# A change to a kernel

A Trainium2 kernel in Tile. Each change is traced through the code before it is run; then its result is given, and at the end why.

## The inputs

From the reference program:

~~~python
kernel_name = 'mk_recurrent_d2_jaxref_r8_4f5700'
~~~

The reference program's inputs, by name, type and shape:

~~~text
L0_attn_x: float32 [16, 256, 128]
L0_attn_Wq: float32 [128, 512]
L0_attn_Wk: float32 [128, 512]
L0_attn_Wv: float32 [128, 128]
L0_attn_Wg: float32 [128, 128]
L0_attn_Wgk1: float32 [128, 16]
L0_attn_Wgk2: float32 [16, 512]
L0_attn_bgk2: float32 [512]
L0_attn_Wo: float32 [128, 128]
L0_attn_gnw: float32 [32]
L0_ffn_Wg: float32 [8, 128]
L0_ffn_W1: float32 [8, 512, 128]
L0_ffn_b1: float32 [8, 512]
L0_ffn_Wo: float32 [128, 256]
L0_ffn_bo: float32 [128]
L1_attn_w_qkv: float32 [128, 384]
L1_attn_w_proj: float32 [128, 128]
L1_ffn_router_w: float32 [16, 128]
L1_ffn_router_bias: float32 [16]
L1_ffn_bank_mag: float32 [16, 128, 256]
L1_ffn_bank_freq: float32 [16, 128, 256]
L1_ffn_bank_phase: float32 [16, 256]
L1_ffn_bank_down: float32 [16, 256, 128]
L1_ffn_norm_w: float32 [128]
~~~

## The kernel

This version passes the check below. Parts that the changes do not touch are left out, as marked.

~~~python
import itertools
import math
from contextlib import ExitStack
import concourse.bass as bass
import concourse.tile as tile
from concourse import mybir
from concourse._compat import with_exitstack
from concourse.masks import make_causal_mask, make_identity, make_lower_triangular, make_upper_triangular
F32 = mybir.dt.float32
I32 = mybir.dt.int32
BF16 = mybir.dt.bfloat16
AF = mybir.ActivationFunctionType
ALU = mybir.AluOpType
AX = mybir.AxisListType
PSUM = bass.MemoryType.PSUM
P = 128
D = 128
SEQ = 256
CH = 64
BT = 512
NTL = BT // P
NSQ = BT // SEQ
GH, DK, DV = 4, 128, 32
LOW = 16
E0, H0 = 8, 256
AH, AD = 16, 8
E1, H1 = 16, 256
CPB = 8
NCH1 = E1 * H1 // P
NT32 = 4096 // P
SLT = (2 * 4096 + E1 * (P - 1)) // P
WROW = 2 * H1 + 2 * D + 2
AHEAD = 12
NEG = -3.0e38
INV2PI = 1.0 / (2.0 * math.pi)
TWOPI = 6.283185
MAGIC = 12582912.0
LN_EXP = "natural_log_exp_and_others"
TRIG = "silu_and_others"
def bc(ap, shape):
    return ap.to_broadcast(shape)
def ib(ap, n):
    s = list(ap.shape)
    return ap.unsqueeze(len(s)).to_broadcast(s + [n])
@with_exitstack
def two_layer_kernel(
    ctx: ExitStack,
    tc: tile.TileContext,
# ... lines 49 to 52 left out
):
    nc = tc.nc
    NT = x.shape[0]
    NB = NT // BT
    cst = ctx.enter_context(tc.tile_pool(name="cst", bufs=1, side="left"))
    xv = x.rearrange("(b t p) d -> b p t d", p=P, t=NTL)
    ov = out.rearrange("(b t p) d -> b p t d", p=P, t=NTL)
    xs = [cst.tile([P, NTL, D], F32, tag=f"x{b}", name=f"x{b}") for b in range(NB)]
    nc.sync.dma_start(xs[0], xv[0])
    c0 = ctx.enter_context(ExitStack())
    keep = c0.enter_context(tc.tile_pool(name="keep", bufs=1, side="right"))
    wp = c0.enter_context(tc.tile_pool(name="wl0", bufs=1, side="right"))
    sb_wq = wp.tile([P, GH * DK], F32, name="sb_wq")
    sb_wk = wp.tile([P, GH * DK], F32, name="sb_wk")
    sb_wvg = wp.tile([P, 2 * D], F32, name="sb_wvg")
    sb_wgk1 = wp.tile([P, LOW], F32, name="sb_wgk1")
    sb_wgk2 = wp.tile([LOW + 1, GH * DK], F32, name="sb_wgk2")
    sb_wo = wp.tile([P, D], F32, name="sb_wo")
    sb_gnw = wp.tile([P, DV], F32, name="sb_gnw")
    sb_wg0 = wp.tile([P, E0], F32, name="sb_wg0")
    sb_w1 = wp.tile([P, E0, 2 * H0], F32, name="sb_w1")
    sb_b1 = wp.tile([P, E0, 4], F32, name="sb_b1")
    sb_wo0 = wp.tile([P, H0 // P, D], F32, name="sb_wo0")
    sb_bo = wp.tile([P, D], F32, name="sb_bo")
    nc.scalar.dma_start(sb_wgk1, wgk1)
    nc.scalar.dma_start(sb_wgk2, wgk2b)
    nc.scalar.dma_start(sb_wvg, wvg)
    nc.scalar.dma_start(sb_wg0, wg0)
    nc.sync.dma_start(sb_wk, wk)
    nc.sync.dma_start(sb_wq, wq)
    nc.scalar.dma_start(sb_wo, wo)
    nc.gpsimd.dma_start(sb_gnw, gnw.partition_broadcast(P))
    for b in range(1, NB):
        nc.sync.dma_start(xs[b], xv[b])
    nc.sync.dma_start(sb_w1[:, 0:4, :], w1[:, 0:4, :])
    nc.sync.dma_start(sb_w1[:, 4:8, :], w1[:, 4:8, :])
    nc.sync.dma_start(sb_b1, b1)
    nc.sync.dma_start(sb_wo0, wo0.rearrange("(c p) d -> p c d", p=P))
    nc.gpsimd.dma_start(sb_bo, bo.partition_broadcast(P))
    ident = cst.tile([P, P], F32, name="ident")
    make_identity(nc, ident)
    upper = cst.tile([P, P], F32, name="upper")
    make_upper_triangular(nc, upper, val=1.0 / 16.0, diag=True)
    nc.gpsimd.memset(upper[0:CH, CH:P], 0.0)
    lower = cst.tile([P, P], F32, name="lower")
    make_lower_triangular(nc, lower, val=1.0 / 16.0, diag=False)
    nc.gpsimd.memset(lower[CH:P, 0:CH], 0.0)
    causal = cst.tile([P, P], F32, name="causal")
    make_causal_mask(nc, causal, mask_val=NEG)
    mhalf = cst.tile([P, 16], F32, name="mhalf")
    nc.gpsimd.memset(mhalf, -0.5)
    rev = cst.tile([P, 16], F32, name="rev")
    nc.gpsimd.iota(rev, pattern=[[-1, 16]], base=16, channel_multiplier=0, allow_small_or_imprecise_dtypes=True)
    hmask = cst.tile([P, 4], F32, name="hmask")
    nc.vector.tensor_reduce(
        hmask, ident.rearrange("p (r j d) -> p j r d", r=4, j=4), AX.XY, ALU.add
    )
    def rsqrt_(pool, out_, var, mul, eps, tag):
        n = out_.free_size()
        t = pool.tile([P, n], F32, tag=tag, name=tag)
        nc.gpsimd.tensor_scalar(t, var, mul, eps, ALU.mult, ALU.add)
        nc.gpsimd.tensor_tensor(out_, t, mhalf[:, :n], ALU.pow)
    def layernorm_T(pool, ps, xb, xnT, xn=None):
        mv = pool.tile([P, NTL, 2], F32, tag="mv", name="mv")
        for t in range(NTL):
            st = pool.tile([P, 6], F32, tag="st", name="st")
            nc.vector.bn_stats(st, xb[:, t, :])
            nc.vector.bn_aggr(mv[:, t, :], st)
        rs = pool.tile([P, NTL], F32, tag="rs", name="rs")
        rsqrt_(pool, rs, mv[:, :, 1], 1.0, 1e-5, "lnv")
        if xn is None:
            xn = pool.tile([P, NTL, D], F32, tag="xn", name="xn")
        pt = ps.tile([P, NTL, P], F32, tag="ps", name="pt")
        for t in range(NTL):
            nc.vector.tensor_scalar(
                xn[:, t, :], xb[:, t, :], mv[:, t, 0:1], rs[:, t : t + 1], ALU.subtract, ALU.mult
            )
            nc.tensor.transpose(pt[:, t, :], xn[:, t, :], ident)
        nc.scalar.copy(xnT, pt.rearrange("p t k -> p (t k)"))
    def top_one(pool, s, ne, oh, m, tag):
        nc.vector.tensor_reduce(m, s, AX.X, ALU.max)
        cand = pool.tile([P, NTL, ne], F32, tag=tag + "c", name=tag + "c")
        nc.vector.tensor_tensor(cand, s, ib(m, ne), ALU.is_equal)
        nc.vector.tensor_tensor(
            cand, cand, bc(rev[:, 16 - ne : 16].unsqueeze(1), [P, NTL, ne]), ALU.mult
        )
        cm = pool.tile([P, NTL], F32, tag=tag + "m", name=tag + "m")
        nc.vector.tensor_reduce(cm, cand, AX.X, ALU.max)
        nc.vector.tensor_tensor(oh, cand, ib(cm, ne), ALU.is_equal)
    def combine_two(pool, comb, oh1, oh2, w1_, w2_, ne, tag):
        tmp = pool.tile([P, NTL, ne], F32, tag=tag, name=tag)
        nc.vector.tensor_tensor(comb, oh1, ib(w1_, ne), ALU.mult)
        nc.vector.tensor_tensor(tmp, oh2, ib(w2_, ne), ALU.mult)
        nc.vector.tensor_tensor(comb, comb, tmp, ALU.add)
    l0 = []
    with ExitStack() as cg:
        big = cg.enter_context(tc.tile_pool(name="gbig", bufs=2, side="right"))
        wk_ = cg.enter_context(tc.tile_pool(name="gwk", bufs=2, side="right"))
        ps = cg.enter_context(tc.tile_pool(name="gps", bufs=6, space=PSUM))
        pa = cg.enter_context(tc.tile_pool(name="gpa", bufs=2, space=PSUM))
        a_bufs = []
        for i in range(2):
            a_sb = big.tile([P, GH, P], F32, tag=f"a{i}", name=f"a{i}", bufs=1)
            nc.gpsimd.memset(a_sb, 0.0)
            a_bufs.append(a_sb)
        nc.scalar.preload_act_table_set(LN_EXP)
        for b in range(NB):
            xnT = keep.tile([P, BT], F32, tag=f"xnT{b}", name=f"xnT{b}")
            s_sb = keep.tile([P, NTL, D], F32, tag=f"s{b}", name=f"s{b}")
            comb = keep.tile([P, NTL, E0], F32, tag=f"comb{b}", name=f"comb{b}")
            l0.append((xnT, s_sb, comb))
            layernorm_T(wk_, ps, xs[b], xnT)
            lowT = wk_.tile([LOW + 1, BT], F32, tag="lowT", name="lowT")
            nc.gpsimd.memset(lowT, 1.0)
            p_low = ps.tile([P, BT], F32, tag="ps", name="p_low")
            nc.tensor.matmul(p_low[:LOW, :], sb_wgk1, xnT, start=True, stop=True)
            nc.scalar.copy(lowT[0:LOW, :], p_low[:LOW, :])
            gk = big.tile([P, NTL, GH * DK], F32, tag="gk", name="gk")
            for t in range(NTL):
                pz = ps.tile([P, BT], F32, tag="ps", name="pz")
                nc.tensor.matmul(pz, lowT[:, t * P : (t + 1) * P], sb_wgk2, start=True, stop=True)
                sp = wk_.tile([P, BT], F32, tag="tmp", name="sp", bufs=4)
                nc.scalar.activation(sp, pz, AF.Abs)
                nc.scalar.activation(sp, sp, AF.Exp, scale=-1.0)
                nc.scalar.activation(sp, sp, AF.Ln, bias=1.0)
                nc.vector.scalar_tensor_tensor(gk[:, t, :], pz, 0.0, sp, ALU.min, ALU.subtract)
            v = wk_.tile([P, NTL, D], F32, tag="v", name="v")
            gt = wk_.tile([P, NTL * GH, DV], F32, tag="gt", name="gt")
            sg = wk_.tile([P, NTL * GH, DV], F32, tag="sg", name="sg")
            gtv = gt.rearrange("p (t h) v -> p t (h v)", t=NTL)
            for u in range(NTL // 2):
                pvg = ps.tile([P, 2, 2 * D], F32, tag="ps", name="pvg")
                for k in range(2):
                    t = 2 * u + k
                    nc.tensor.matmul(pvg[:, k, :], xnT[:, t * P : (t + 1) * P], sb_wvg, start=True, stop=True)
                nc.vector.tensor_copy(v[:, 2 * u : 2 * u + 2, :], pvg[:, :, 0:D])
                nc.scalar.copy(gtv[:, 2 * u : 2 * u + 2, :], pvg[:, :, D : 2 * D])
            nc.scalar.activation(sg, gt, AF.Exp, scale=-1.0)
            nc.vector.tensor_scalar(sg, sg, 1.0, None, ALU.add)
            nc.vector.reciprocal(sg, sg)
            nc.gpsimd.tensor_tensor(sg, sg, gt, ALU.mult)
            nc.gpsimd.tensor_tensor(sg, sg, bc(sb_gnw.unsqueeze(1), [P, NTL * GH, DV]), ALU.mult)
            plg = ps.tile([P, NTL, E0], F32, tag="ps", name="plg")
            for t in range(NTL):
                nc.tensor.matmul(plg[:, t, :], xnT[:, t * P : (t + 1) * P], sb_wg0, start=True, stop=True)
            sc = wk_.tile([P, NTL, E0], F32, tag="sc", name="sc")
            mx = wk_.tile([P, NTL], F32, tag="mx", name="mx")
            nc.vector.tensor_reduce(mx, plg, AX.X, ALU.max)
            nc.vector.tensor_tensor(sc, plg, ib(mx, E0), ALU.subtract)
            nc.scalar.activation(sc, sc, AF.Exp)
            sm = wk_.tile([P, NTL], F32, tag="sm", name="sm")
            nc.vector.tensor_reduce(sm, sc, AX.X, ALU.add)
            nc.vector.reciprocal(sm, sm)
            nc.vector.tensor_tensor(sc, sc, ib(sm, E0), ALU.mult)
            oh1 = wk_.tile([P, NTL, E0], F32, tag="oh1", name="oh1")
            oh2 = wk_.tile([P, NTL, E0], F32, tag="oh2", name="oh2")
            tv1 = wk_.tile([P, NTL], F32, tag="tv1", name="tv1")
            tv2 = wk_.tile([P, NTL], F32, tag="tv2", name="tv2")
# ... lines 211 to 213 left out
            den = wk_.tile([P, NTL], F32, tag="den", name="den")
            nc.vector.tensor_tensor(den, tv1, tv2, ALU.add)
            nc.vector.tensor_scalar(den, den, 1e-9, None, ALU.add)
            nc.vector.reciprocal(den, den)
            nc.vector.tensor_tensor(tv1, tv1, den, ALU.mult)
            nc.vector.tensor_tensor(tv2, tv2, den, ALU.mult)
            combine_two(wk_, comb, oh1, oh2, tv1, tv2, E0, "cmb")
            kg = big.tile([P, NTL, GH * DK], F32, tag="kg", name="kg")
            for t in range(NTL):
                pd = ps.tile([P, GH * DK], F32, tag="ps", name="pd")
                nc.tensor.matmul(pd, lower, gk[:, t, :], start=True, stop=True)
                nc.scalar.activation(kg[:, t, :], pd, AF.Exp)
                pk = ps.tile([P, GH * DK], F32, tag="ps", name="pk")
                nc.tensor.matmul(pk, xnT[:, t * P : (t + 1) * P], sb_wk, start=True, stop=True)
                nc.vector.tensor_tensor(kg[:, t, :], pk, kg[:, t, :], ALU.mult)
            qg = big.tile([P, GH, BT], F32, tag="qg", name="qg")
            ki = big.tile([P, GH, BT], F32, tag="ki", name="ki")
            gl = wk_.tile([P, GH, BT // CH], F32, tag="gl", name="gl")
            for h in range(GH):
                hs = slice(h * DK, (h + 1) * DK)
                pg = ps.tile([P, BT], F32, tag="ps", name="pg")
                for t in range(NTL):
                    nc.tensor.matmul(pg[:, t * P : (t + 1) * P], gk[:, t, hs], upper, start=True, stop=True)
                nc.scalar.activation(qg[:, h, :], pg, AF.Exp)
                nc.scalar.activation(ki[:, h, :], pg, AF.Exp, scale=-1.0)
                nc.vector.tensor_copy(gl[:, h, :], qg[:, h, CH - 1 : BT : CH])
                pq = ps.tile([P, BT], F32, tag="ps", name="pq")
                nc.tensor.matmul(pq, sb_wq[:, hs], xnT, start=True, stop=True)
                nc.vector.scalar_tensor_tensor(qg[:, h, :], pq, DK**-0.5, qg[:, h, :], ALU.mult, ALU.mult)
                pk = ps.tile([P, BT], F32, tag="ps", name="pk2")
                nc.tensor.matmul(pk, sb_wk[:, hs], xnT, start=True, stop=True)
                nc.vector.tensor_tensor(ki[:, h, :], pk, ki[:, h, :], ALU.mult)
            states = [None]
            for c in range(SEQ // CH - 1):
                pds = ps.tile([P, NSQ, GH, DV], F32, tag="ps", name="pds")
                for s in range(NSQ):
                    t = s * (SEQ // P) + c // 2
                    r = slice((c % 2) * CH, (c % 2 + 1) * CH)
                    for h in range(GH):
                        nc.tensor.matmul(
                            pds[:, s, h, :], kg[r, t, h * DK : (h + 1) * DK], v[r, t, h * DV : (h + 1) * DV],
                            start=True, stop=True,
                        )
                st = wk_.tile([P, NSQ, GH, DV], F32, tag=f"S{c}", name=f"S{c}")
                if c == 0:
                    nc.vector.tensor_copy(st, pds)
                else:
                    glv = gl.rearrange("p h (s c) -> p s h c", s=NSQ)[:, :, :, c]
                    nc.vector.tensor_tensor(st, states[-1], ib(glv, DV), ALU.mult)
                    nc.vector.tensor_tensor(st, st, pds, ALU.add)
                states.append(st)
            po = pa.tile([P, NTL, GH, DV], F32, tag="po", name="po")
            for t in range(NTL):
                s, ck = t // (SEQ // P), 2 * (t % (SEQ // P))
                pA = ps.tile([P, GH, P], F32, tag="ps", name="pA")
                for h in range(GH):
                    nc.tensor.matmul(
                        pA[:, h, :], ki[:, h, t * P : (t + 1) * P], qg[:, h, t * P : (t + 1) * P],
                        start=True, stop=True,
                    )
                a_sb = a_bufs[t % 2]
                nc.vector.copy_predicated(a_sb, bc(upper.bitcast(I32).unsqueeze(1), [P, GH, P]), pA)
                for h in range(GH):
                    nc.tensor.matmul(
                        po[:, t, h, :], a_sb[:, h, :], v[:, t, h * DV : (h + 1) * DV],
                        start=True, stop=False, skip_group_check=True,
                    )
                    for k in range(2):
                        st = states[ck + k]
                        if st is None:
                            continue
                        lo = t * P + k * CH
                        nc.tensor.matmul(
                            po[k * CH : (k + 1) * CH, t, h, :], qg[:, h, lo : lo + CH], st[:, s, h, :],
                            start=False, stop=True, skip_group_check=True,
                        )
            sq = wk_.tile([P, NTL * GH, DV], F32, tag="tmp", name="sq", bufs=4)
            pov = po.rearrange("p t h v -> p (t h) v")
            nc.scalar.activation(sq, pov, AF.Square)
            ss = wk_.tile([P, NTL * GH], F32, tag="ss", name="ss")
            nc.vector.tensor_reduce(ss, sq, AX.X, ALU.add)
            rs = wk_.tile([P, NTL * GH], F32, tag="rso", name="rso")
            rsqrt_(wk_, rs, ss, 1.0 / DV, 1e-5, "rsv")
            y = wk_.tile([P, NTL * GH, DV], F32, tag="y", name="y")
            nc.vector.tensor_tensor(y, pov, ib(rs, DV), ALU.mult)
            nc.vector.tensor_tensor(y, y, sg, ALU.mult)
            yf = y.rearrange("p (t h) v -> p t (h v)", t=NTL)
            pt = ps.tile([P, NTL, P], F32, tag="ps", name="pyt")
            for t in range(NTL):
                nc.tensor.transpose(pt[:, t, :], yf[:, t, :], ident)
            yT = wk_.tile([P, NTL, P], F32, tag="yT", name="yT")
            nc.scalar.copy(yT, pt)
            p_s = ps.tile([P, NTL, D], F32, tag="ps", name="p_s")
            for t in range(NTL):
                nc.tensor.matmul(p_s[:, t, :], yT[:, t, :], sb_wo, start=True, stop=True)
            nc.scalar.copy(s_sb, p_s)
    w1p = ctx.enter_context(tc.tile_pool(name="wl1", bufs=1, side="left"))
    sb_wqkv = w1p.tile([P, 3 * D], F32, name="sb_wqkv")
    sb_wproj = w1p.tile([P, D], F32, name="sb_wproj")
    sb_wr = w1p.tile([P, E1], F32, name="sb_wr")
    sb_br = w1p.tile([P, E1], F32, name="sb_br")
    sb_nw = w1p.tile([P, D], F32, name="sb_nw")
# ... lines 316 to 323 left out
    dram = ctx.enter_context(tc.tile_pool(name="dram", bufs=1, space=bass.MemoryType.DRAM))
    xsd = dram.tile([SLT * P, D], F32, name="xsd")
    osd = dram.tile([SLT * P, D], F32, name="osd")
    bank = dram.tile([E1, P, WROW], F32, name="bank")
# ... lines 328 to 333 left out
    zero = w1p.tile([P, D], F32, name="zero")
    nc.gpsimd.memset(zero, 0.0)
    nc.sync.dma_start(xsd.rearrange("(j p) d -> p j d", p=P), bc(zero.unsqueeze(1), [P, SLT, D]))
    with ExitStack() as cf:
        wk_ = cf.enter_context(tc.tile_pool(name="fwk", bufs=2, side="right"))
        ps = cf.enter_context(tc.tile_pool(name="fps", bufs=5, space=PSUM))
        pp = cf.enter_context(tc.tile_pool(name="fpp", bufs=3, space=PSUM))
        EG = 2
        for b in range(NB):
            xnT, s_sb, comb = l0[b]
            csum = wk_.tile([P, NTL], F32, tag="csum", name="csum")
            nc.vector.tensor_reduce(csum, comb, AX.X, ALU.add)
            acc = wk_.tile([P, NTL, D], F32, tag="acc", name="acc")
            for t in range(NTL):
                nc.vector.tensor_scalar(acc[:, t, :], sb_bo, csum[:, t : t + 1], None, ALU.mult)
            for e0 in range(0, E0, EG):
                gts = []
                for e in range(e0, e0 + EG):
                    for c in range(2):
                        pb = ps.tile([P, BT], F32, tag="ps", name="pb")
# ... lines 354 to 356 left out
                        sb = wk_.tile([P, BT], F32, tag="sgb", name="sgb", bufs=4)
                        nc.scalar.activation(sb, pb, AF.Sigmoid, bias=sb_b1[:, e, 2 + c : 3 + c])
                        p_a = ps.tile([P, BT], F32, tag="ps", name="p_a")
                        nc.tensor.matmul(p_a, sb_w1[:, e, c * P : (c + 1) * P], xnT, start=True, stop=True)
                        gT = wk_.tile([P, BT], F32, tag="gT", name="gT", bufs=12)
# ... lines 362 to 365 left out
                for u in range(NTL // 2):
                    pe = pp.tile([P, 2, EG, D], F32, tag="pe", name="pe")
# ... lines 368 to 382 left out
            sl = wk_.tile([P, NTL, D], F32, tag="sl", name="sl")
# ... lines 384 to 388 left out
    scale = 1.0 / math.sqrt(AD)
    rp = ctx.enter_context(tc.tile_pool(name="route", bufs=1))
    wgt = rp.tile([P, 2, NT32], F32, name="wgt")
    dst = [rp.tile([P, NT32], I32, name=f"dst{c}") for c in range(2)]
    emap = rp.tile([1, SLT], I32, name="emap")
    with ExitStack() as c1:
        kp = c1.enter_context(tc.tile_pool(name="l1keep", bufs=1))
        xnTs = [kp.tile([P, BT], F32, name=f"xnT1{b}") for b in range(NB)]
        xns = [kp.tile([P, NTL, D], F32, name=f"xn1{b}") for b in range(NB)]
        s_sbs = xns
        sb_wqk = []
        for name, c0_ in (("q", 0), ("k", D)):
            wa = kp.tile([P, 4, 32], F32, name=f"w{name}a")
            wb = kp.tile([P, 4, 32], F32, name=f"w{name}b")
# ... lines 403 to 409 left out
        mrow = kp.tile([P, 4], F32, name="mrow")
# ... lines 411 to 413 left out
        qmask = kp.tile([P, 4], F32, name="qmask")
        nc.vector.tensor_tensor(qmask[:, 0:3], hmask[:, 0:3], mrow[:, 0:3], ALU.add)
        nc.vector.tensor_tensor(qmask[:, 3:4], hmask[:, 0:1], mrow[:, 3:4], ALU.add)
        identb = kp.tile([P, P], BF16, name="identb")
        nc.vector.tensor_copy(identb, ident)
        ident2 = kp.tile([P, 2, P], F32, name="ident2")
        for i in range(2):
            nc.vector.tensor_copy(ident2[:, i, :], ident)
        mq = kp.tile([P, 4, P], BF16, name="mq")
        nc.vector.tensor_copy(mq, bc(causal.unsqueeze(1), [P, 4, P]))
        causT = kp.tile([P, P], F32, name="causT")
        make_lower_triangular(nc, causT, val=NEG, diag=False)
        mk = kp.tile([P, 4, P], BF16, name="mk")
        nc.vector.tensor_copy(mk, bc(causT.unsqueeze(1), [P, 4, P]))
        negms, vas, vbs = [], [], []
        for i in range(3):
            ng = kp.tile([P, 4, 32], F32, name=f"negm{i}")
            nc.vector.memset(ng, 0.0)
            negms.append(ng)
        for i in range(2):
            va = kp.tile([P, NTL, 4, 32], F32, name=f"va{i}")
            vb = kp.tile([P, NTL, 4, 32], F32, name=f"vb{i}")
# ... lines 436 to 440 left out
        wk_ = cr.enter_context(tc.tile_pool(name="rwk", bufs=2))
        ps = cr.enter_context(tc.tile_pool(name="rps", bufs=4, space=PSUM))
        rt = cr.enter_context(tc.tile_pool(name="rt", bufs=1))
        ups = rt.tile([P, P], F32, name="ups")
        make_upper_triangular(nc, ups, val=1.0, diag=False)
        ones = rt.tile([P, P], F32, name="ones")
        nc.gpsimd.memset(ones, 1.0)
        iot = rt.tile([1, SLT], F32, name="iot")
        nc.gpsimd.iota(iot, pattern=[[1, SLT]], base=0, channel_multiplier=0, allow_small_or_imprecise_dtypes=True)
        oh1 = rt.tile([P, NT32, E1], F32, name="oh1a")
        oh2 = rt.tile([P, NT32, E1], F32, name="oh2a")
        cm = rt.tile([P, NT32 + 1, E1], F32, name="cm")
        nc.vector.memset(cm[:, 0, :], 0.0)
        def route(b):
# ... lines 455 to 457 left out
            plg = ps.tile([P, NTL, E1], F32, tag="ps", name="plg1")
            for t in range(NTL):
                nc.tensor.matmul(plg[:, t, :], xnT[:, t * P : (t + 1) * P], sb_wr, start=True, stop=True)
            sc = wk_.tile([P, NTL, E1], F32, tag="sc", name="sc1")
            nc.vector.tensor_tensor(sc, plg, bc(sb_br.unsqueeze(1), [P, NTL, E1]), ALU.add)
            tv1 = wk_.tile([P, NTL], F32, tag="tv1", name="tv11")
            tv2 = wk_.tile([P, NTL], F32, tag="tv2", name="tv21")
# ... lines 465 to 473 left out
            mask = wk_.tile([P, NTL, E1], F32, tag="mask", name="mask")
# ... lines 475 to 478 left out
        def dispatch():
            pc = ps.tile([P, E1], F32, tag="ps", name="pc")
            nc.tensor.matmul(pc, ones, cm[:, NT32, :], start=True, stop=True)
            nt = wk_.tile([P, E1], F32, tag="nt", name="nt")
            nc.vector.tensor_scalar(nt, pc, 63.5, 1.0 / P, ALU.add, ALU.mult)
            nc.vector.tensor_scalar(nt, nt, MAGIC, MAGIC, ALU.add, ALU.subtract)
            inc = wk_.tile([P, E1], F32, tag="inc", name="inc")
            nc.vector.tensor_tensor_scan(inc, ones[:, :E1], nt, 0.0, ALU.mult, ALU.add)
            base = wk_.tile([P, E1], F32, tag="base", name="base")
            nc.vector.tensor_tensor(base, inc, nt, ALU.subtract)
            nc.vector.tensor_scalar(base, base, float(P), None, ALU.mult)
            msk = wk_.tile([P, NT32, E1], F32, tag="y", name="msk")
            nc.vector.tensor_tensor(msk, oh1, oh2, ALU.add)
            rk = ps.tile([P, NT32, E1], F32, tag="ps", name="rk")
            nc.tensor.matmul(rk, ups, msk, start=True, stop=False)
            nc.tensor.matmul(rk, ones, cm[:, 0:NT32, :], start=False, stop=True)
            slot = wk_.tile([P, NT32, E1], F32, tag="y", name="slot")
            nc.vector.tensor_tensor(slot, rk, bc(base.unsqueeze(1), [P, NT32, E1]), ALU.add)
            for c, oh in enumerate((oh1, oh2)):
                pick = wk_.tile([P, NT32, E1], F32, tag="yT", name="pick")
                nc.vector.tensor_tensor(pick, slot, oh, ALU.mult)
                dsf = wk_.tile([P, NT32], F32, tag="dsf", name="dsf")
                nc.vector.tensor_reduce(dsf, pick, AX.X, ALU.add)
                nc.vector.tensor_copy(dst[c], dsf)
            ge = wk_.tile([1, SLT, E1], F32, tag="km", name="ge")
# ... lines 504 to 506 left out
            em = wk_.tile([1, SLT], F32, tag="em", name="em")
# ... lines 508 to 521 left out
        def attention():
            NQ = NT32
            kept, qms, prs, yxs, ys = {}, {}, {}, {}, {}
            def setup(b):
                xnT = xnTs[b]
                qT, kT = [], []
                for i, (wq_, wk__) in enumerate(((wqA, wkA), (wqB, wkB))):
                    pq = ps.tile([P, BT], F32, tag="ps", name="pq1")
                    nc.tensor.matmul(pq, wq_, xnT, start=True, stop=True)
                    q_ = wk_.tile([P, BT], F32, tag=f"qT{i}", name=f"qT{i}")
                    nc.vector.tensor_copy(q_, pq)
                    pk = ps.tile([P, BT], F32, tag="ps", name="pk1")
                    nc.tensor.matmul(pk, wk__, xnT, start=True, stop=True)
                    k_ = wk_.tile([P, BT], F32, tag=f"kT{i}", name=f"kT{i}")
# ... lines 536 to 538 left out
                km = wk_.tile([P, 3, BT], F32, tag="km", name="km")
                for j in range(3):
                    nc.vector.tensor_scalar(km[:, j, :], kT[0], hmask[:, j : j + 1], None, ALU.mult)
                pv = ps.tile([P, NTL, D], F32, tag="ps", name="pv1")
# ... lines 543 to 552 left out
            def maxima(i):
# ... lines 554 to 558 left out
                for u in range(2 + 2 * qi):
                    S = pS.tile([P, 2, 4, P], F32, tag="S", name="Sq")
# ... lines 561 to 581 left out
            def queries(i):
# ... lines 583 to 585 left out
                pq = ps.tile([P, 2, P], F32, tag="ps", name="pqm")
# ... lines 587 to 589 left out
                qm = wk_.tile([P, 4, P], F32, tag="qm", name="qm")
# ... lines 591 to 595 left out
            def probabilities(i):
# ... lines 597 to 600 left out
                for kt in range(qi + 1):
                    pr = wk_.tile([P, 4, 4, P], F32, tag="pr", name="pr", bufs=3)
# ... lines 603 to 605 left out
                    for u in range(2):
                        S = pS.tile([P, 2, 4, P], F32, tag="S", name="Sk")
# ... lines 608 to 619 left out
            def weighted(i):
# ... lines 621 to 623 left out
                yx = pp.tile([P, 4, P], F32, tag="yx", name="yx")
# ... lines 625 to 633 left out
                yt = wk_.tile([P, 4, P], F32, tag="yt", name="yt")
                nc.vector.tensor_copy(yt, yx)
                yxs[i] = yt
            def normed(i):
                b, t = i // NTL, i % NTL
                yt = yxs.pop(i)
                pt = ps.tile([P, 4, P], F32, tag="ps", name="pyt1")
# ... lines 641 to 643 left out
                rec = wk_.tile([P, 4, 4], F32, tag="rec", name="rec")
                nc.vector.reciprocal(rec[:, 0:3, :], pt4[:, 0:3, :, 24])
                nc.vector.reciprocal(rec[:, 3, :], pt4[:, 3, :, 0])
                if t == 0:
                    ys[b] = wk_.tile([P, NTL, 4, 4, AD], F32, tag="y", name="y1", bufs=1)
# ... lines 649 to 653 left out
                if t == NTL - 1:
                    yf = ys.pop(b).rearrange("p t j s d -> p t (j s d)")
                    pt = ps.tile([P, NTL, P], F32, tag="ps", name="pyT1")
                    for t_ in range(NTL):
                        nc.tensor.transpose(pt[:, t_, :], yf[:, t_, :], ident)
                    yT = wk_.tile([P, NTL, P], F32, tag="yT", name="yT1", bufs=1)
                    nc.scalar.copy(yT, pt)
                    p_s = ps.tile([P, NTL, D], F32, tag="ps", name="p_s1")
# ... lines 662 to 679 left out
        def experts(tiles, regs, other, steps):
            nc.scalar.preload_act_table_set(LN_EXP)
            xg = hp.tile([P, len(tiles), D], F32, tag="xg", name="xg")
            j0 = tiles[0]
            got = nc.sync.dma_start(xg, xsd[j0 * P : (j0 + len(tiles)) * P, :].rearrange("(j p) d -> p j d", p=P))
            for put in puts:
                tc.add_manual_dep(
# ... lines 687 to 691 left out
            for i0 in range(0, len(tiles), 4):
                n4 = min(4, len(tiles) - i0)
                pt = pf_.tile([P, 4, P], F32, tag="pf", name="pxt")
                for i in range(n4):
                    nc.tensor.transpose(pt[:, i, :], xg[:, i0 + i, :], ident)
                xgT = hp.tile([P, 4, P], F32, tag="xgT", name="xgT", bufs=3)
                nc.scalar.copy(xgT[:, 0:n4, :], pt[:, 0:n4, :])
                xgTs.append(xgT)
            for i, j in enumerate(tiles):
                wt = hp.tile([P, WROW], F32, tag="wt", name="wt", bufs=CPB + 2)
# ... lines 702 to 706 left out
            for i0 in range(0, len(tiles), 2):
                n2 = min(2, len(tiles) - i0)
                pf = pf_.tile([P, 4, P], F32, tag="pf", name="pf")
# ... lines 710 to 714 left out
                z = hp.tile([P, 4, P], F32, tag="z", name="z", bufs=2)
# ... lines 716 to 720 left out
                v = hp.tile([P, 4, P], F32, tag="v", name="vt", bufs=CPB // 2 + 1)
# ... lines 722 to 732 left out
            for i0 in range(0, len(tiles), 2):
                n = 2 * min(2, len(tiles) - i0)
                pm = pf_.tile([P, 4, P], F32, tag="pf", name="pm")
# ... lines 736 to 741 left out
                th = hp.tile([P, 4, P], F32, tag="th", name="th", bufs=CPB // 2 + 1)
# ... lines 743 to 749 left out
            og = hp.tile([P, len(tiles), D], F32, tag="og", name="og", bufs=1)
            for i0 in range(0, len(tiles), 4):
                n4 = min(4, len(tiles) - i0)
                pe = pf_.tile([P, 4, D], F32, tag="pf", name="pe1")
# ... lines 754 to 762 left out
        def finish(b):
            gg = hp.tile([P, 2, NTL, D], F32, tag="xg", name="gg")
# ... lines 765 to 774 left out
            acc = wk_.tile([P, NTL, D], F32, tag="qT0", name="acc1")
            nc.vector.tensor_tensor(acc, gg[:, 0], gg[:, 1], ALU.add)
            sq = wk_.tile([P, NTL, D], F32, tag="kT0", name="sq1")
            nc.vector.tensor_tensor(sq, acc, acc, ALU.mult)
            ss = wk_.tile([P, NTL], F32, tag="ss", name="ss1")
            nc.vector.tensor_reduce(ss, sq, AX.X, ALU.add)
            rs = wk_.tile([P, NTL], F32, tag="rso", name="rso1")
# ... lines 782 to 790 left out
        with tc.manual_schedule(engines={mybir.EngineType.Activation}):
# ... lines 792 to 796 left out
            wk_ = c1.enter_context(tc.tile_pool(name="l1wk", bufs=2))
            hp = c1.enter_context(tc.tile_pool(name="l1h", bufs=2))
            pS = c1.enter_context(tc.tile_pool(name="l1pS", bufs=2, space=PSUM))
            ps = c1.enter_context(tc.tile_pool(name="l1ps", bufs=1, space=PSUM))
            pp = c1.enter_context(tc.tile_pool(name="l1pp", bufs=1, space=PSUM))
            pf_ = c1.enter_context(tc.tile_pool(name="l1pf", bufs=2, space=PSUM))
# ... lines 803 to 818 left out
_OUT = ((16, 256, 128), "float32")
def _laid_out(i):
    import numpy as np
    a = {k: np.asarray(v) for k, v in i.items()}
# ... lines 823 to 847 left out
def kernel(**inputs):
# ... lines 849 to 852 left out
    for name, a in _laid_out(inputs).items():
        arrays[f"in_{name}_dram"] = a
        args.append(
            nc.dram_tensor(f"in_{name}_dram", a.shape, mybir.dt.from_np(a.dtype), kind="ExternalInput").ap()
        )
    o = nc.dram_tensor("out_0_dram", (16 * 256, D), F32, kind="ExternalOutput").ap()
# ... lines 859 to 863 left out
~~~

## The check

Each version is built for the chip and then run in the instruction-level simulator with its race detector on. The run must end, and the outputs must be finite and agree with the reference within bounds. A version can fail by a data race, a semaphore race, a deadlock, NaN or inf, wrong values, a read of memory that it has not written, or a refusal by the build. The simulator fills memory that was never written with NaN and refuses most reads of bytes that still belong to an earlier tile. Tile gives a tile its slot at its first write; tiles of one tag take their slots in the order in which the code first writes them, while other ready work may be reordered; a deadlock over slots is found when the kernel is built.

## Change 1, to the kernel above

~~~diff
--- before.py
+++ after.py
@@ -65,23 +65,27 @@
     sb_wq = wp.tile([P, GH * DK], F32, name="sb_wq")
     sb_wk = wp.tile([P, GH * DK], F32, name="sb_wk")
     sb_wvg = wp.tile([P, 2 * D], F32, name="sb_wvg")
-    sb_wgk1 = wp.tile([P, LOW], F32, name="sb_wgk1")
-    sb_wgk2 = wp.tile([LOW + 1, GH * DK], F32, name="sb_wgk2")
+    sb_wgk1 = wp.tile([P, GH * 32], F32, name="sb_wgk1")
+    sb_wgk2 = wp.tile([P, DK], F32, name="sb_wgk2")
     sb_wo = wp.tile([P, D], F32, name="sb_wo")
-    sb_gnw = wp.tile([P, DV], F32, name="sb_gnw")
+    sb_gnw = wp.tile([P, 1], F32, name="sb_gnw")
     sb_wg0 = wp.tile([P, E0], F32, name="sb_wg0")
     sb_w1 = wp.tile([P, E0, 2 * H0], F32, name="sb_w1")
     sb_b1 = wp.tile([P, E0, 4], F32, name="sb_b1")
     sb_wo0 = wp.tile([P, H0 // P, D], F32, name="sb_wo0")
     sb_bo = wp.tile([P, D], F32, name="sb_bo")
-    nc.scalar.dma_start(sb_wgk1, wgk1)
-    nc.scalar.dma_start(sb_wgk2, wgk2b)
+    nc.vector.memset(sb_wgk1, 0.0)
+    nc.vector.memset(sb_wgk2, 0.0)
+    for h in range(GH):
+        nc.scalar.dma_start(sb_wgk1[:, 32 * h : 32 * h + LOW], wgk1)
+        nc.scalar.dma_start(sb_wgk2[32 * h : 32 * h + LOW + 1, :], wgk2b[:, h * DK : (h + 1) * DK])
     nc.scalar.dma_start(sb_wvg, wvg)
     nc.scalar.dma_start(sb_wg0, wg0)
     nc.sync.dma_start(sb_wk, wk)
     nc.sync.dma_start(sb_wq, wq)
     nc.scalar.dma_start(sb_wo, wo)
-    nc.gpsimd.dma_start(sb_gnw, gnw.partition_broadcast(P))
+    for h in range(GH):
+        nc.scalar.dma_start(sb_gnw[h * DV : (h + 1) * DV, :], gnw.unsqueeze(1))
     for b in range(1, NB):
         nc.sync.dma_start(xs[b], xv[b])
     nc.sync.dma_start(sb_w1[:, 0:4, :], w1[:, 0:4, :])
@@ -92,11 +96,7 @@
     ident = cst.tile([P, P], F32, name="ident")
     make_identity(nc, ident)
     upper = cst.tile([P, P], F32, name="upper")
-    make_upper_triangular(nc, upper, val=1.0 / 16.0, diag=True)
-    nc.gpsimd.memset(upper[0:CH, CH:P], 0.0)
-    lower = cst.tile([P, P], F32, name="lower")
-    make_lower_triangular(nc, lower, val=1.0 / 16.0, diag=False)
-    nc.gpsimd.memset(lower[CH:P, 0:CH], 0.0)
+    make_upper_triangular(nc, upper, val=1.0, diag=True)
     causal = cst.tile([P, P], F32, name="causal")
     make_causal_mask(nc, causal, mask_val=NEG)
     mhalf = cst.tile([P, 16], F32, name="mhalf")
@@ -107,6 +107,18 @@
     nc.vector.tensor_reduce(
         hmask, ident.rearrange("p (r j d) -> p j r d", r=4, j=4), AX.XY, ALU.add
     )
+    one16 = cst.tile([P, 1], F32, name="one16")
+    nc.vector.tensor_reduce(one16, ident.rearrange("p (s r) -> p r s", s=4)[:, LOW : LOW + 1, :], AX.X, ALU.add)
+    eps5 = cst.tile([P, 1], F32, name="eps5")
+    nc.gpsimd.memset(eps5, 1e-5)
+    rmask = wp.tile([P, 2 * BT], F32, name="rmask")
+    nc.gpsimd.memset(rmask, 1.0)
+    nc.gpsimd.memset(rmask[:, 0 : 2 * BT : CH], 0.0)
+    blk = wp.tile([P, P], F32, name="blk")
+    nc.gpsimd.memset(blk, 0.0)
+    for h in range(GH):
+        nc.gpsimd.memset(blk[h * DV : (h + 1) * DV, h * DV : (h + 1) * DV], 1.0 / DV)
+    nc.vector.tensor_scalar(sb_wo, sb_wo, sb_gnw, None, ALU.mult)
     def rsqrt_(pool, out_, var, mul, eps, tag):
         n = out_.free_size()
         t = pool.tile([P, n], F32, tag=tag, name=tag)
@@ -148,50 +160,93 @@
     with ExitStack() as cg:
         big = cg.enter_context(tc.tile_pool(name="gbig", bufs=2, side="right"))
         wk_ = cg.enter_context(tc.tile_pool(name="gwk", bufs=2, side="right"))
-        ps = cg.enter_context(tc.tile_pool(name="gps", bufs=6, space=PSUM))
-        pa = cg.enter_context(tc.tile_pool(name="gpa", bufs=2, space=PSUM))
+        p2 = cg.enter_context(tc.tile_pool(name="gp2", bufs=2, space=PSUM))
+        ps = cg.enter_context(tc.tile_pool(name="gps", bufs=3, space=PSUM))
+        pa = cg.enter_context(tc.tile_pool(name="gpa", bufs=1, space=PSUM))
         a_bufs = []
-        for i in range(2):
+        for i in range(4):
             a_sb = big.tile([P, GH, P], F32, tag=f"a{i}", name=f"a{i}", bufs=1)
             nc.gpsimd.memset(a_sb, 0.0)
             a_bufs.append(a_sb)
         nc.scalar.preload_act_table_set(LN_EXP)
-        for b in range(NB):
+        held = {}
+        def decays(b):
             xnT = keep.tile([P, BT], F32, tag=f"xnT{b}", name=f"xnT{b}")
             s_sb = keep.tile([P, NTL, D], F32, tag=f"s{b}", name=f"s{b}")
             comb = keep.tile([P, NTL, E0], F32, tag=f"comb{b}", name=f"comb{b}")
             l0.append((xnT, s_sb, comb))
             layernorm_T(wk_, ps, xs[b], xnT)
-            lowT = wk_.tile([LOW + 1, BT], F32, tag="lowT", name="lowT")
-            nc.gpsimd.memset(lowT, 1.0)
+            yield
             p_low = ps.tile([P, BT], F32, tag="ps", name="p_low")
-            nc.tensor.matmul(p_low[:LOW, :], sb_wgk1, xnT, start=True, stop=True)
-            nc.scalar.copy(lowT[0:LOW, :], p_low[:LOW, :])
-            gk = big.tile([P, NTL, GH * DK], F32, tag="gk", name="gk")
-            for t in range(NTL):
-                pz = ps.tile([P, BT], F32, tag="ps", name="pz")
-                nc.tensor.matmul(pz, lowT[:, t * P : (t + 1) * P], sb_wgk2, start=True, stop=True)
-                sp = wk_.tile([P, BT], F32, tag="tmp", name="sp", bufs=4)
+            nc.tensor.matmul(p_low, sb_wgk1, xnT, start=True, stop=True)
+            lowT = wk_.tile([P, BT], F32, tag="lowT", name="lowT")
+            nc.scalar.activation(lowT, p_low, AF.Identity, bias=one16)
+            eg = big.tile([P, GH, BT], F32, tag="eg", name="eg")
+            eis = []
+            mid = wk_.tile([P, GH * NTL], F32, tag="mid", name="mid")
+            for u in range(GH // 2):
+                hs = slice(2 * u, 2 * u + 2)
+                pz = p2.tile([P, 2, BT], F32, tag="p2", name="pz")
+                for c in range(2):
+                    r = slice(32 * (2 * u + c), 32 * (2 * u + c) + 32)
+                    nc.tensor.matmul(pz[:, c], sb_wgk2[r, :], lowT[r, :], start=True, stop=True)
+                sp = wk_.tile([P, 2, BT], F32, tag="sp", name="sp")
                 nc.scalar.activation(sp, pz, AF.Abs)
                 nc.scalar.activation(sp, sp, AF.Exp, scale=-1.0)
                 nc.scalar.activation(sp, sp, AF.Ln, bias=1.0)
-                nc.vector.scalar_tensor_tensor(gk[:, t, :], pz, 0.0, sp, ALU.min, ALU.subtract)
+                nc.vector.scalar_tensor_tensor(sp, pz, 0.0, sp, ALU.min, ALU.subtract)
+                cum = wk_.tile([P, 2, BT], F32, tag="cum", name="cum", bufs=1)
+                nc.vector.tensor_tensor_scan(
+                    cum.rearrange("p h i -> p (h i)"), rmask, sp.rearrange("p h i -> p (h i)"), 0.0,
+                    ALU.mult, ALU.add,
+                )
+                ev = cum.rearrange("p h (t c i) -> p (h t) c i", t=NTL, c=2)[:, :, 0, :]
+                nc.vector.tensor_copy(mid[:, 2 * u * NTL : (2 * u + 2) * NTL], ev[:, :, CH - 1])
+                nc.vector.tensor_tensor(ev, ev, ib(mid[:, 2 * u * NTL : (2 * u + 2) * NTL], CH), ALU.subtract)
+                nc.scalar.activation(eg[:, hs], cum, AF.Exp, scale=1.0 / 16.0)
+                ei = wk_.tile([P, 2, BT], F32, tag="ei", name="ei")
+                eis.append(ei)
+                nc.scalar.activation(ei, cum, AF.Exp, scale=-1.0 / 16.0)
+                yield
+            qg = big.tile([P, GH, BT], F32, tag="qg", name="qg")
+            kk = big.tile([P, GH, BT], F32, tag="kk", name="kk")
+            for u in range(GH // 2):
+                hs = slice(2 * u, 2 * u + 2)
+                for dst_, w_ in ((qg, sb_wq), (kk, sb_wk)):
+                    pq = p2.tile([P, 2, BT], F32, tag="p2", name="pq")
+                    for c in range(2):
+                        h = 2 * u + c
+                        nc.tensor.matmul(pq[:, c], w_[:, h * DK : (h + 1) * DK], xnT, start=True, stop=True)
+                    if dst_ is qg:
+                        nc.vector.scalar_tensor_tensor(qg[:, hs], pq, DK**-0.5, eg[:, hs], ALU.mult, ALU.mult)
+                    else:
+                        nc.vector.tensor_tensor(kk[:, hs], pq, eis[u], ALU.mult)
+                yield
+            nc.scalar.activation(mid, mid, AF.Exp, scale=1.0 / 16.0)
+            far = wk_.tile([P, GH, NSQ], F32, tag="far", name="far")
+            nc.vector.tensor_tensor(
+                far, eg.rearrange("p h (t i) -> p h t i", t=NTL)[:, :, 0::2, P - 1],
+                mid.rearrange("p (h t) -> p h t", h=GH)[:, :, 1::2], ALU.mult,
+            )
+            kg = big.tile([P, GH, NSQ, P], F32, tag="kg", name="kg")
+            nc.gpsimd.tensor_tensor(
+                kg, kk.rearrange("p h (s t i) -> p h s t i", s=NSQ, t=2)[:, :, :, 0, :], ib(far, P), ALU.mult
+            )
+            yield
             v = wk_.tile([P, NTL, D], F32, tag="v", name="v")
-            gt = wk_.tile([P, NTL * GH, DV], F32, tag="gt", name="gt")
-            sg = wk_.tile([P, NTL * GH, DV], F32, tag="sg", name="sg")
-            gtv = gt.rearrange("p (t h) v -> p t (h v)", t=NTL)
-            for u in range(NTL // 2):
-                pvg = ps.tile([P, 2, 2 * D], F32, tag="ps", name="pvg")
-                for k in range(2):
-                    t = 2 * u + k
-                    nc.tensor.matmul(pvg[:, k, :], xnT[:, t * P : (t + 1) * P], sb_wvg, start=True, stop=True)
-                nc.vector.tensor_copy(v[:, 2 * u : 2 * u + 2, :], pvg[:, :, 0:D])
-                nc.scalar.copy(gtv[:, 2 * u : 2 * u + 2, :], pvg[:, :, D : 2 * D])
-            nc.scalar.activation(sg, gt, AF.Exp, scale=-1.0)
-            nc.vector.tensor_scalar(sg, sg, 1.0, None, ALU.add)
-            nc.vector.reciprocal(sg, sg)
-            nc.gpsimd.tensor_tensor(sg, sg, gt, ALU.mult)
-            nc.gpsimd.tensor_tensor(sg, sg, bc(sb_gnw.unsqueeze(1), [P, NTL * GH, DV]), ALU.mult)
+            pv = ps.tile([P, NTL, D], F32, tag="ps", name="pv")
+            for t in range(NTL):
+                nc.tensor.matmul(pv[:, t, :], xnT[:, t * P : (t + 1) * P], sb_wvg[:, 0:D], start=True, stop=True)
+            nc.scalar.copy(v, pv)
+            pg = ps.tile([P, BT], F32, tag="ps", name="pg")
+            nc.tensor.matmul(pg, sb_wvg[:, D : 2 * D], xnT, start=True, stop=True)
+            sg = wk_.tile([P, BT], F32, tag="sg", name="sg")
+            nc.scalar.activation(sg, pg, AF.Exp, scale=-1.0)
+            nc.scalar.activation(sg, sg, AF.Ln, bias=1.0)
+            nc.scalar.activation(sg, sg, AF.Exp, scale=-1.0)
+            nc.vector.tensor_tensor(sg, pg, sg, ALU.mult)
+            held[b] = (qg, kk, kg, v, sg, s_sb)
+            yield
             plg = ps.tile([P, NTL, E0], F32, tag="ps", name="plg")
             for t in range(NTL):
                 nc.tensor.matmul(plg[:, t, :], xnT[:, t * P : (t + 1) * P], sb_wg0, start=True, stop=True)
@@ -218,95 +273,59 @@
             nc.vector.tensor_tensor(tv1, tv1, den, ALU.mult)
             nc.vector.tensor_tensor(tv2, tv2, den, ALU.mult)
             combine_two(wk_, comb, oh1, oh2, tv1, tv2, E0, "cmb")
-            kg = big.tile([P, NTL, GH * DK], F32, tag="kg", name="kg")
-            for t in range(NTL):
-                pd = ps.tile([P, GH * DK], F32, tag="ps", name="pd")
-                nc.tensor.matmul(pd, lower, gk[:, t, :], start=True, stop=True)
-                nc.scalar.activation(kg[:, t, :], pd, AF.Exp)
-                pk = ps.tile([P, GH * DK], F32, tag="ps", name="pk")
-                nc.tensor.matmul(pk, xnT[:, t * P : (t + 1) * P], sb_wk, start=True, stop=True)
-                nc.vector.tensor_tensor(kg[:, t, :], pk, kg[:, t, :], ALU.mult)
-            qg = big.tile([P, GH, BT], F32, tag="qg", name="qg")
-            ki = big.tile([P, GH, BT], F32, tag="ki", name="ki")
-            gl = wk_.tile([P, GH, BT // CH], F32, tag="gl", name="gl")
-            for h in range(GH):
-                hs = slice(h * DK, (h + 1) * DK)
-                pg = ps.tile([P, BT], F32, tag="ps", name="pg")
-                for t in range(NTL):
-                    nc.tensor.matmul(pg[:, t * P : (t + 1) * P], gk[:, t, hs], upper, start=True, stop=True)
-                nc.scalar.activation(qg[:, h, :], pg, AF.Exp)
-                nc.scalar.activation(ki[:, h, :], pg, AF.Exp, scale=-1.0)
-                nc.vector.tensor_copy(gl[:, h, :], qg[:, h, CH - 1 : BT : CH])
-                pq = ps.tile([P, BT], F32, tag="ps", name="pq")
-                nc.tensor.matmul(pq, sb_wq[:, hs], xnT, start=True, stop=True)
-                nc.vector.scalar_tensor_tensor(qg[:, h, :], pq, DK**-0.5, qg[:, h, :], ALU.mult, ALU.mult)
-                pk = ps.tile([P, BT], F32, tag="ps", name="pk2")
-                nc.tensor.matmul(pk, sb_wk[:, hs], xnT, start=True, stop=True)
-                nc.vector.tensor_tensor(ki[:, h, :], pk, ki[:, h, :], ALU.mult)
-            states = [None]
-            for c in range(SEQ // CH - 1):
-                pds = ps.tile([P, NSQ, GH, DV], F32, tag="ps", name="pds")
-                for s in range(NSQ):
-                    t = s * (SEQ // P) + c // 2
-                    r = slice((c % 2) * CH, (c % 2 + 1) * CH)
+            yield
+        def mixed(b):
+            qg, kk, kg, v, sg, s_sb = held.pop(b)
+            po = pa.tile([P, BT], F32, tag="po", name="po")
+            for s in range(NSQ):
+                for t in (2 * s, 2 * s + 1):
+                    pA = ps.tile([P, GH, P], F32, tag="ps", name="pA")
                     for h in range(GH):
+                        ts = slice(t * P, (t + 1) * P)
+                        nc.tensor.matmul(pA[:, h, :], kk[:, h, ts], qg[:, h, ts], start=True, stop=True)
+                    nc.vector.copy_predicated(a_bufs[t], bc(upper.bitcast(I32).unsqueeze(1), [P, GH, P]), pA)
+                pf = ps.tile([P, GH, P], F32, tag="ps", name="pf0")
+                for h in range(GH):
+                    ts = slice((2 * s + 1) * P, (2 * s + 2) * P)
+                    nc.tensor.matmul(pf[:, h, :], kg[:, h, s, :], qg[:, h, ts], start=True, stop=True)
+                a_off = wk_.tile([P, GH, P], F32, tag="aoff", name="aoff")
+                nc.scalar.copy(a_off, pf)
+                for t in (2 * s, 2 * s + 1):
+                    for h in range(GH):
+                        r = slice(h * DV, (h + 1) * DV)
                         nc.tensor.matmul(
-                            pds[:, s, h, :], kg[r, t, h * DK : (h + 1) * DK], v[r, t, h * DV : (h + 1) * DV],
-                            start=True, stop=True,
+                            po[r, t * P : (t + 1) * P], v[:, t, r], a_bufs[t][:, h, :],
+                            start=True, stop=(t % 2 == 0), skip_group_check=True,
                         )
-                st = wk_.tile([P, NSQ, GH, DV], F32, tag=f"S{c}", name=f"S{c}")
-                if c == 0:
-                    nc.vector.tensor_copy(st, pds)
-                else:
-                    glv = gl.rearrange("p h (s c) -> p s h c", s=NSQ)[:, :, :, c]
-                    nc.vector.tensor_tensor(st, states[-1], ib(glv, DV), ALU.mult)
-                    nc.vector.tensor_tensor(st, st, pds, ALU.add)
-                states.append(st)
-            po = pa.tile([P, NTL, GH, DV], F32, tag="po", name="po")
-            for t in range(NTL):
-                s, ck = t // (SEQ // P), 2 * (t % (SEQ // P))
-                pA = ps.tile([P, GH, P], F32, tag="ps", name="pA")
-                for h in range(GH):
-                    nc.tensor.matmul(
-                        pA[:, h, :], ki[:, h, t * P : (t + 1) * P], qg[:, h, t * P : (t + 1) * P],
-                        start=True, stop=True,
-                    )
-                a_sb = a_bufs[t % 2]
-                nc.vector.copy_predicated(a_sb, bc(upper.bitcast(I32).unsqueeze(1), [P, GH, P]), pA)
-                for h in range(GH):
-                    nc.tensor.matmul(
-                        po[:, t, h, :], a_sb[:, h, :], v[:, t, h * DV : (h + 1) * DV],
-                        start=True, stop=False, skip_group_check=True,
-                    )
-                    for k in range(2):
-                        st = states[ck + k]
-                        if st is None:
-                            continue
-                        lo = t * P + k * CH
-                        nc.tensor.matmul(
-                            po[k * CH : (k + 1) * CH, t, h, :], qg[:, h, lo : lo + CH], st[:, s, h, :],
-                            start=False, stop=True, skip_group_check=True,
-                        )
-            sq = wk_.tile([P, NTL * GH, DV], F32, tag="tmp", name="sq", bufs=4)
-            pov = po.rearrange("p t h v -> p (t h) v")
-            nc.scalar.activation(sq, pov, AF.Square)
-            ss = wk_.tile([P, NTL * GH], F32, tag="ss", name="ss")
-            nc.vector.tensor_reduce(ss, sq, AX.X, ALU.add)
-            rs = wk_.tile([P, NTL * GH], F32, tag="rso", name="rso")
-            rsqrt_(wk_, rs, ss, 1.0 / DV, 1e-5, "rsv")
-            y = wk_.tile([P, NTL * GH, DV], F32, tag="y", name="y")
-            nc.vector.tensor_tensor(y, pov, ib(rs, DV), ALU.mult)
-            nc.vector.tensor_tensor(y, y, sg, ALU.mult)
-            yf = y.rearrange("p (t h) v -> p t (h v)", t=NTL)
-            pt = ps.tile([P, NTL, P], F32, tag="ps", name="pyt")
-            for t in range(NTL):
-                nc.tensor.transpose(pt[:, t, :], yf[:, t, :], ident)
-            yT = wk_.tile([P, NTL, P], F32, tag="yT", name="yT")
-            nc.scalar.copy(yT, pt)
+                    if t % 2:
+                        for h in range(GH):
+                            r = slice(h * DV, (h + 1) * DV)
+                            nc.tensor.matmul(
+                                po[r, t * P : (t + 1) * P], v[:, t - 1, r], a_off[:, h, :],
+                                start=False, stop=True, skip_group_check=True,
+                            )
+                yield
+            sq = wk_.tile([P, BT], F32, tag="sq", name="sq")
+            nc.scalar.activation(sq, po, AF.Square)
+            pss = ps.tile([P, BT], F32, tag="ps", name="pss")
+            nc.tensor.matmul(pss, blk, sq, start=True, stop=True)
+            nc.scalar.activation(sq, pss, AF.Ln, bias=eps5)
+            nc.scalar.activation(sq, sq, AF.Exp, scale=-0.5)
+            yT = wk_.tile([P, BT], F32, tag="sq", name="yT")
+            nc.vector.tensor_tensor(yT, po, sq, ALU.mult)
+            nc.vector.tensor_tensor(yT, yT, sg, ALU.mult)
+            yield
             p_s = ps.tile([P, NTL, D], F32, tag="ps", name="p_s")
             for t in range(NTL):
-                nc.tensor.matmul(p_s[:, t, :], yT[:, t, :], sb_wo, start=True, stop=True)
+                nc.tensor.matmul(p_s[:, t, :], yT[:, t * P : (t + 1) * P], sb_wo, start=True, stop=True)
             nc.scalar.copy(s_sb, p_s)
+        for b in range(NB + 1):
+            both = [decays(b)] if b < NB else []
+            both += [mixed(b - 1)] if b else []
+            while both:
+                for g in list(both):
+                    if next(g, both) is both:
+                        both.remove(g)
     w1p = ctx.enter_context(tc.tile_pool(name="wl1", bufs=1, side="left"))
     sb_wqkv = w1p.tile([P, 3 * D], F32, name="sb_wqkv")
     sb_wproj = w1p.tile([P, D], F32, name="sb_wproj")
~~~

### Trace

1. Hunks in order.
 - Loads: `sb_wgk1` becomes [128,128], `sb_wgk2` [128,128], `sb_gnw` [128,1]; vector memsets and per-head scalar-queue DMAs.
 - Constants: `upper` holds 1.0 with no chunk cut, and `lower` goes.
 - New: `one16`, `eps5`, `rmask` [128,1024], `blk`; `sb_wo` is scaled by `sb_gnw`.
 - Pools: PSUM `gp2` (2 bufs), `gps` (3), `gpa` (1); four `a_bufs`.
 - The block loop becomes generators `decays(b)` and `mixed(b)`. Gates come from a scan, and new tiles include `eg`, `ei`, `cum`, `mid`, `far`, `kk`, `aoff`.
 - The state recurrence, the token-major norm and the y transposes go; a driver loop interleaves the generators.

2. Packed gate weights. `sb_wgk1[:, 32 * h : 32 * h + LOW]` fills columns 0-15, 32-47, 64-79 and 96-111; the memset leaves the rest 0. `sb_wgk2` rows 32h..32h+16 hold head h's 128 columns, row 32h+16 being the bias row that formerly met the ones row of `lowT`. Who supplies the ones now? `one16` sums `ident[p, 32s+16]` over s, so it is 1 for p = 16, 48, 80, 112 and 0 elsewhere. `p_low` is 0 on those rows, so `AF.Identity, bias=one16` gives 1 there and 0 on rows 17-31 of each group. All 128 rows are written, so no NaN enters a K=32 matmul. Memset followed by DMA on the same tile is a tracked write-after-write.

3. Gate matmuls. For u=0, rows 0:32 and 32:64; for u=1, rows 64:96 and 96:128. The Trainium skill allows operand starts of 0/32/64/96, and says different row tiles must not write one bank at once. `pz[:, c]` is 512 fp32 = 2048 bytes, so c=0 and c=1 are separate banks, and u=1 takes the other slot of `gp2`. The next user of a slot waits for its ScalarE and VectorE readers. No two row tiles share a bank.

4. PSUM total: 2 x 2 + 3 + 1 = 8 banks, exactly the eight. `pv`, `pA` and `pf0` are [4,128] fp32 = 2048 bytes, one bank each. ScalarE and VectorE reads of 1024 fp32 span two banks; `pS` tiles of [2,4,128] are already that size.

5. Scan. `rmask` is 0 at columns 0, 64, ..., 960, so state = mask*state + sp restarts every 64 tokens and at the head boundary 512. The `dispatch` call `tensor_tensor_scan(inc, ones[:, :E1], nt, 0.0, ALU.mult, ALU.add)` has the same operand order and accumulates. `ev` has shape [128,8,64], with strides 512 and 128 merging exactly since 4*128=512. `mid` copies column 63 before the subtraction, both on VectorE over tracked bytes. After it, chunk 0 holds G_i minus G_63 and chunk 1 holds the sum from 64. Within a 128-token tile q_i k_j exp(G_i-G_j) is therefore right for every pair, including j in chunk 0 with i in chunk 1. That accounts for dropping the `upper` cut and the 1/16 values: `scale=1.0 / 16.0` replaces the latter.

6. Does any exponent explode? The stretch either side of the reference is 64 tokens, as it was. Masked entries with j in chunk 1 and i in chunk 0 multiply two growing factors; at about -0.7 per token each is near exp(2.8), so finite. `copy_predicated` drops them; the zeroed `a_bufs` keep 0 there.

7. Far block. For j in the even tile and i in the odd tile the decay needs exp(-cum_j), the end of the even tile, and the odd tile's first-chunk total. `far` = `eg` at column 127 of tiles 0 and 2 times exp(mid/16) of tiles 1 and 3, shape [128,4,2]. For h=2, s=1 that is `eg[:,2,2*128+127]` and `mid[2*4+3]`: matching. `kg` selects t=0 of each pair from `kk`. All three GpSimd operands are SBUF with h, s, i free dims. With two tiles per sequence, nothing older is required, so removing the states loses no term.

8. Output accumulation in one bank. `po[r, ...]` with r = 0, 32, 64, 96 are four column tiles in different quadrants; the skill allows those to share a bank. In quadrant h the issue order is t=0 start; t=1 start; t=1 with `a_off`, start=False; then t=2 start. The t=1 start clears the quadrant's bits over the whole bank and sets columns 128-255, which the start=False matmul then adds onto. Columns 0-127 are finished, so losing bits costs no data. Could t=2's start be issued before t=1's add? That would turn the add into an overwrite. Same-bank TensorE instructions keep queue order within one tile, so the code order stands. The last trip, t=3, repeats t=1.

9. Orientation. `v[:, t, r]` as stationary [128 tokens, 32] and `a_bufs[t][:, h, :]` [j, i] give po[(h v), i], already transposed, so `yT` feeds `sb_wo` directly. `blk` holds 1/32 per head square, so `pss` is the per-head mean on each of its 32 partitions; Ln with `eps5`, then Exp at -0.5, yields rsqrt. `sg` is pg*exp(-ln(1+exp(-pg))), which is silu, in (h v) by token layout from `sb_wvg[:, D : 2 * D]`. The norm weight moved into rows of `sb_wo`: row 32h+v times gnw[v]. The scaling reads `sb_wo` and `sb_gnw` after their DMAs through tracked dependencies.

10. Operand legality. `tensor_tensor(sg, pg, sg)`, the `pq` products and `yT` each take a single PSUM input. GpSimd touches only SBUF. `one16`, `eps5` and `sb_gnw` are [128,1] fp32 scalars. Each K=128, M=32 matmul starts its output at a quadrant.

11. Slots and the driver. `next(g, both) is both` marks exhaustion, and each generator yields None otherwise. At b=3, `decays(3)` and `mixed(2)` alternate; `held` tiles have two bufs, and slot reuse by block 3 needs `mixed(1)`, finished in the previous outer trip. No `ps` tile is carried across a yield: each is evacuated before it. `po` has one slot, released by the last `yT` product before the next block writes. `ei` has two slots for two trips, read by `kk` before the next block. `sq` and `yT` share a tag of two slots and chain forward only. No cycle appears.

12. Space. `gbig` goes from 69632 to 65536 bytes per partition. `gwk` gains about 2 KiB, `wl0` about 3.4 KiB. Per partition, `keep` 33792, `wl0` near 30000, `cst` near 18500, `gbig` 65536 and `gwk` near 48000 come to about 196000 against roughly 212992.

13. Left-out lines: 211-213 sit in `decays` and fill `oh1`, `tv1` and their partners. Whether an omitted line used `lower` or the old `upper` scale cannot be read; no printed line does.

14. Weighing: algebra, masks, banks and slots all close. The riskiest new access is the start=False add into `po` beside other starts in its bank, closed by the issue order of `start=False, stop=True` straight after the same tile's start. Residual risk is the builder's treatment of partition-96 operands, and small rounding shifts reaching the later top-two routing. The forecast is a pass.

Verdict before the run: it passes the check (chance of passing: 82 in 100).

### Result

The version passed the check.

## Why change 1 passed

A near version read memory that it had not written, or went out of bounds:

~~~text
RuntimeError: Attempt to read data for psum tensor pA_348 (id: 14) accessed memory that's potentially conflicting with
  - pg_266 (line 250, id: 10)
~~~

From that version to this one (the hunks that bear on the fault; 2 others are left out):

~~~diff
--- before.py
+++ after.py
@@ -200,4 +201,7 @@
                     ALU.mult, ALU.add,
                 )
+                ev = cum.rearrange("p h (t c i) -> p (h t) c i", t=NTL, c=2)[:, :, 0, :]
+                nc.vector.tensor_copy(mid[:, 2 * u * NTL : (2 * u + 2) * NTL], ev[:, :, CH - 1])
+                nc.vector.tensor_tensor(ev, ev, ib(mid[:, 2 * u * NTL : (2 * u + 2) * NTL], CH), ALU.subtract)
                 nc.scalar.activation(eg[:, hs], cum, AF.Exp, scale=1.0 / 16.0)
                 ei = wk_.tile([P, 2, BT], F32, tag="ei", name="ei")
@@ -291,13 +282,11 @@
                     pA = ps.tile([P, GH, P], F32, tag="ps", name="pA")
                     for h in range(GH):
-                        nc.tensor.matmul(pA[0:CH, h, 0:CH], kk[:, h, t, 0, :], qg[:, h, t, 0, :], start=True, stop=True)
-                        nc.tensor.matmul(
-                            pA[:, h, CH:P], kk[:, h, t, 1:3, :].rearrange("p c i -> p (c i)"), qg[:, h, t, 1, :],
-                            start=True, stop=True,
-                        )
+                        ts = slice(t * P, (t + 1) * P)
+                        nc.tensor.matmul(pA[:, h, :], kk[:, h, ts], qg[:, h, ts], start=True, stop=True)
                     nc.vector.copy_predicated(a_bufs[t], bc(upper.bitcast(I32).unsqueeze(1), [P, GH, P]), pA)
                 pf = ps.tile([P, GH, P], F32, tag="ps", name="pf0")
                 for h in range(GH):
-                    nc.tensor.matmul(pf[:, h, :], kg[:, h, s, :], qg[:, h, 2 * s + 1, 0::2, :], start=True, stop=True)
+                    ts = slice((2 * s + 1) * P, (2 * s + 2) * P)
+                    nc.tensor.matmul(pf[:, h, :], kg[:, h, s, :], qg[:, h, ts], start=True, stop=True)
                 a_off = wk_.tile([P, GH, P], F32, tag="aoff", name="aoff")
                 nc.scalar.copy(a_off, pf)
~~~

The easiest place to break is the read of `pA` by `copy_predicated(a_bufs[t], ..., pA)`. It takes the whole [128, 4, 128] source, although the predicate `upper` is zero wherever row j exceeds column i.

The passing line is `nc.tensor.matmul(pA[:, h, :], kk[:, h, ts], qg[:, h, ts], ...)`. For each of four heads it writes 128 partitions by 128 columns, so every byte read was written by this tile.

The near version wrote `pA[0:CH, h, 0:CH]` and `pA[:, h, CH:P]`. Partitions 64 to 127, columns 0 to 63 of each head stayed unwritten: 256 of 512 columns on those partitions. `pA` and `pg` share tag `ps`, three slots in `gps`, so those bytes still belonged to `pg`. The message names that pair.

The deciding rule is stated with the check: most reads of bytes still belonging to an earlier tile are refused. The predicate does not excuse the source read, as the message shows.

The full product also needs usable factors over 128 tokens. Subtracting `mid` from chunk 0 refers both chunks to the end of column 63, so one `kk` and one `qg` serve every pair. What the near version would give on a chip is not run.

The trace in hindsight. The forecast was right, but no step asked whether all of `pA` is written before the predicated read. Step 6 came nearest, noting that `copy_predicated` drops masked entries, yet treated only their size; its -0.7 per token is an assumption. Step 14 ranked the `po` add as riskiest instead.

Two details in step 11 are false. "`po` has one slot, released by the last `yT` product": the last reader of `po` is the first of the two, `tensor_tensor(yT, po, sq, ALU.mult)`. "`held` tiles have two bufs": `s_sb` is in `keep` with one, under its own tag per block.

The pass settles, for the check, step 14's doubts about partition-96 operands and rounding into the routing. Step 13 rested on omitted lines.

To carry over. When a matmul output is cut down to the blocks a mask keeps, check that the later predicated copy still reads only bytes its own PSUM tile has written, because the mask does not narrow the read of its source.
